# A change to a kernel

A Trainium2 kernel in raw Bass. Each change is traced through the code before it is run; then its result is given, and at the end why.

## The inputs

The reference program's inputs, by name, type and shape:

~~~text
L0_attn_a_h: float32 [8, 512, 128]
L0_attn_a_Wqvk: float32 [128, 384]
L0_attn_a_Wo: float32 [128, 128]
L0_attn_b_Wq: float32 [128, 128]
L0_attn_b_bq: float32 [128]
L0_attn_b_Wdown: float32 [128, 32]
L0_attn_b_bdown: float32 [32]
L0_attn_b_Wup: float32 [32, 256]
L0_attn_b_bup: float32 [256]
L0_attn_b_Wout: float32 [128, 128]
L0_attn_b_bout: float32 [128]
L0_ffn_gate_w: float32 [128, 24]
L0_ffn_gate_b: float32 [24]
L0_ffn_w1: float32 [24, 128, 512]
L0_ffn_b1: float32 [24, 512]
L0_ffn_w2: float32 [24, 512, 128]
L0_ffn_b2: float32 [24, 128]
~~~

## The kernel

This version passes the check below. Parts that the changes do not touch are left out, as marked.

~~~python
import math
from contextlib import ExitStack
import concourse.bass as bass
from concourse import mybir
F32 = mybir.dt.float32
BF16 = mybir.dt.bfloat16
I32 = mybir.dt.int32
ALU = mybir.AluOpType
ACT = mybir.ActivationFunctionType
AX = mybir.AxisListType
P = 128
D = 128
BATCH, SEQ = 8, 512
TILES = BATCH * SEQ // P
TPB = SEQ // P
H, HD = 16, 8
QUADS = H // 4
UNITS = BATCH * QUADS
STEPS = 10
LAG = 15
AHEAD = 6
SPLIT_AHEAD = 2
PT_SLOTS = 2 * STEPS
QS_RING, KT_RING, V_RING = 4, 4, 12
RING = 2 * TPB
EPS = 1e-5
NEG = -1e30
SLOTS = 6
HEADW = 64
HALF = 64
K48 = SLOTS * HD
LATENT = 32
NE, FF = 24, 512
FC = FF // P
GT = 4
# ... lines 36 to 46 left out
def hybrid_layer(nc, h, Wqvk, Wo, gate_w, gate_b, w1, w2pack, b1, b2, Wq, bq, Wdown, bdown, Wup, bup, Wout, bout, out):
    ctx = ExitStack()
    with ctx:
# ... lines 50 to 56 left out
        X = sb("X", [P, TILES, D])
        NHALF = sb("NHALF", [P, GT])
        ONE = sb("ONE", [P, 1])
        IDF = sb("IDF", [P, P])
# ... lines 61 to 65 left out
        WQ = sb("WQ", [D, 3 * D])
# ... lines 67 to 69 left out
        QK = sb("QK", [P, 2, 2, QUADS, TPB, 4 * HD])
        R1 = sb("R1", [P, 2, D])
        QS = sb("QS", [P, QS_RING, 4 * TPB, HEADW], BF16)
        KS = sb("KS", [P, 2, 4 * TPB, HEADW], BF16)
        QT = sb("QT", [P, 2, 2, TPB, P], BF16)
        QT2 = sb("QT2", [P, 2, 2, TPB, P], BF16)
        KT = sb("KT", [P, KT_RING, 2, TPB, P], BF16)
        V = sb("V", [P, V_RING, H, HD + 1])
        PX = sb("PX", [P, 2, 4, 4])
        NMP = sb("NMP", [P, 2, 2, TPB, 4])
# ... lines 80 to 82 left out
        RS = sb("RS", [P, 4 * TPB])
        WV = sb("WV", [P, TPB, D])
        WVT = sb("WVT", [D, TPB, P])
# ... lines 86 to 89 left out
        spent_wv = WV[:, :, :].rearrange("p t c -> p (t c)")
# ... lines 91 to 99 left out
        RSD = sb("RSD", [P, RING])
        SHIFT = sb("SHIFT", [P, RING])
# ... lines 102 to 104 left out
        SHG = sb("SHG", [P, GT])
# ... lines 106 to 149 left out
        f_pow = sem("f_pow")
        f_rstd = sem("f_rstd")
# ... lines 152 to 209 left out
        QKR = in_keys[:, 0:16 * D].rearrange("p (a b h d) -> p a b h d", a=RING, b=2, h=H)
        VB = spent_qk[:, 0:8 * D].rearrange("p (a h d) -> p a h d", a=RING, h=H)
        PROD = weights[:, 8 * FF:16 * FF].rearrange("p (a h g d) -> p a h g d", a=2, h=H, g=H)
        ATT = spent_qk[:, 12 * D:16 * D].rearrange("p (a h g) -> p a h g", a=2, h=H)
        AMX = sb("AMX", [P, 2, H])
        spent_qs = QS[:, :, :, :].rearrange("p r t c -> p (r t c)").bitcast(F32)
        PROD2 = [x.rearrange("p (g h d) -> p g h d", g=H, h=H) for x in (weights[:, 16 * FF:20 * FF], spent_qs)]
        ASUM = sb("ASUM", [P, H])
        ARS = sb("ARS", [P, 2, H])
# ... lines 219 to 243 left out
        banks = [ps(f"bank{i}", [P, SEQ]) for i in range(8)]
        psA, psB = banks[0:2], banks[2:4]
        psO, psM = banks[4], banks[5]
        psT = banks[6][:, :].bitcast(BF16).rearrange("p (g s t) -> p g s t", g=2, s=TPB)
        psG = banks[7]
# ... lines 249 to 255 left out
        psXI, psH, psY = banks[0:2], banks[2:4], banks[4:6]
        psP, psF, psS = banks[0:2], banks[2], banks[4:6]
        EX = [banks[i][:, 0:H * H].rearrange("p (h g) -> p h g", h=H) for i in (3, 6)]
        x_in = [sem(f"x_in{b}") for b in range(BATCH)]
        w_in = sem("w_in")
        const_a = sem("const_a")
        const_ready = sem("const_ready")
        xn_done = sem("xn_done")
        xT_done = sem("xT_done")
        xT_copied = sem("xT_copied")
        qkv_done = sem("qkv_done")
        qk_copied = sem("qk_copied")
# ... lines 268 to 281 left out
        nm_done = sem("nm_done")
        m_done = sem("m_done")
        scoresB_done = sem("scoresB_done")
        exp_done = sem("exp_done")
        pv_done = sem("pv_done")
        o_copied = sem("o_copied")
        oT_done = sem("oT_done")
        rs_done = sem("rs_done")
        wv_done = sem("wv_done")
        wvT_done = sem("wvT_done")
        wvT_copied = sem("wvT_copied")
        wo_done = sem("wo_done")
        x1_done = sem("x1_done")
        out_sent = sem("out_sent")
        const_v = sem("const_v")
        h_v = h.rearrange("b (t p) d -> p (b t) d", p=P)
        out_v = out.rearrange("b (t p) d -> p (b t) d", p=P)
        block = ctx.enter_context(nc.Block())
        def wait(eng, semaphore, n):
            if not isinstance(n, int) or n > 0:
                eng.wait_ge(semaphore, n)
        def exists(T):
            return not isinstance(T, int) or 0 <= T < TILES
        def routed(n):
            return not isinstance(n, int) or 0 <= n < TILES // GT
        STATS_J = {5: 0, 6: 1, 7: 2, 8: 3, 10: 4, 11: 5}
        NORM_J = {13: 0, 14: 1, 17: 2, 18: 3}
        TURN_J, COPY_J, SECOND_J, LOGITS_J, EXP_J, RANKS_J = 20, 21, 22, 23, 35, 36
        TOP_J = {24: 0, 25: 1, 26: 2, 27: 3, 28: 4, 29: 5, 30: 6, 31: 7, 32: 8, 33: 9, 34: 10, 35: 11}
        ROWS_J = {37: 0, 38: 1, 40: 2, 41: 3}
# ... lines 312 to 318 stand in the diff
        def ready(u):
            return min(max(u, 0), UNITS)
        def batches_added(u):
            return min(max((u - 2) // 4, 0), BATCH)
        def routes(n):
            return [(g, n - 40 * g - 60) for g in range(GROUPS) if 0 <= n - 40 * g - 60 < 80]
        def ffn_consts_pool(pool):
            pool.memset(UT[:, :], 1.0).then_inc(f_const, 1)
            pool.memset(ONESB[:, :], 1.0).then_inc(f_const, 1)
            pool.memset(ONES_E[:, :], 1.0).then_inc(f_const, 1)
            pool.memset(ONER[:, :], 1.0).then_inc(f_const, 1)
            pool.memset(XI[:, :, :], 0.0).then_inc(f_const, 1)
            pool.iota(IOTA_E[:, :], pattern=[[1, NE]], base=0, channel_multiplier=0,
                      allow_small_or_imprecise_dtypes=True).then_inc(f_const, 1)
            pool.iota(IOTA_J[:, :], pattern=[[0, 1]], base=0, channel_multiplier=1,
                      allow_small_or_imprecise_dtypes=True).then_inc(f_const, 1)
            pool.iota(RUN0[:, :], pattern=[[REGION, NE]], base=0, channel_multiplier=0,
                      allow_small_or_imprecise_dtypes=True).then_inc(f_const, 1)
            pool.iota(DEST[:, :, :], pattern=[[P, TILES], [TOKENS, 2]], base=0, channel_multiplier=1).then_inc(f_const, 1)
            pool.wait_ge(f_const, 9)
            pool.affine_select(out=UT[:, :], in_=UT[:, :], compare_op=ALU.is_gt, fill=0.0, base=0,
                               pattern=[[1, P]], channel_multiplier=-1).then_inc(f_const, 1)
            pool.iota(XI_I[:, :, D + 1], pattern=[[0, STEP]], base=NOWHERE, channel_multiplier=0).then_inc(f_const, 1)
        def empty_rows(sp, ph, c):
            places = rows_in.rearrange("(e r) w -> e r w", r=REGION)
            chunk = P * STEP
            for e in range(0, NE, 6):
                sp.dma_start(places[e:e + 6, c * chunk:(c + 1) * chunk, :].rearrange("e (p a) w -> p e (a w)", p=P),
                             XI[:, :, :].rearrange("p a w -> p (a w)").unsqueeze(1).broadcast_to([P, 6, STEP * ROW_W])
                             ).then_inc(f_empty[c], 16)
# ... lines 349 to 362 left out
        def tiles_at(x, T, count=1):
            return x[:, bass.ds(T, count), :]
        def row_at(x, T):
            return x[:, bass.ds(T, 1), :].rearrange("p a d -> p (a d)")
        def group_stats(dve, n, T0, par, i):
            if i == 0:
                wait(dve, f_var, n)
            if i < 2:
                for t in range(2 * i, 2 * i + 2):
                    a = dve.bn_stats(STAT[:, t, :], row_at(X, T0 + t))
                if i == 1:
                    a.then_inc(f_stat, 1)
            if i == 2:
                dve.wait_ge(f_stat, n + 1)
            if i >= 2:
                a = dve.bn_aggr(MEAN[:, par * GT + i - 2, :], STAT[:, i - 2, :])
            if i == 5:
                a.then_inc(f_var, 1)
# ... lines 381 to 388 left out
        def group_deviation(pool, n, par):
            group = slice(par * GT, (par + 1) * GT)
            deviation(pool, n, MEAN[:, group, :], RSD[:, group], SHIFT[:, group], f_var, f_pow, f_rstd)
# ... lines 392 to 400 left out
        def group_power(pool, n, par):
            group = slice(par * GT, (par + 1) * GT)
            power(pool, n, MEAN[:, group, :], RSD[:, group], SHIFT[:, group], f_eps, bf_pow, f_rstd)
# ... lines 404 to 407 left out
        def route_stats(dve, n, T0, i):
            if i == 0:
                wait(dve, r_var, n)
            if i < 2:
                for t in range(2 * i, 2 * i + 2):
                    a = dve.bn_stats(STG[:, t, :], row_at(X, T0 + t))
# ... lines 414 to 425 left out
        def route_normalize(act, n, par, T0, t):
# ... lines 427 to 429 left out
            a = act.activation(XG[:, par, t, 0, 0:D], row_at(X, T0 + t), ACT.Identity, scale=RSG[:, t:t + 1],
                               bias=SHG[:, t:t + 1])
# ... lines 432 to 436 left out
        def route_transpose(pe, n, par):
            pe.wait_ge(r_xg, n + 1)
            wait(pe, r_pos, n)
            for t in range(GT):
                mm = pe.transpose(psG[:, t * P:(t + 1) * P], XG[:, par, t, 0, 0:D], IDF[:, :])
            mm.then_inc(r_xT, 1)
        def route_copy(act, n):
            act.wait_ge(r_xT, n + 1)
            act.activation(XGT[:, :, :], psG[:, :].rearrange("p (t c) -> p t c", t=GT), ACT.Copy).then_inc(r_xTc, 1)
        def route_second(act, n, par):
            act.wait_ge(r_xg, n + 1)
            act.activation(XG[:, par, :, 1, 0:D], XG[:, par, :, 0, 0:D], ACT.Copy).then_inc(r_xg2, 1)
# ... lines 449 to 464 left out
        def route_top(dve, n, i):
# ... lines 466 to 470 left out
            if i in (1, 7):
                a = dve.tensor_reduce(TOP[:, k, :], LG[:, :, :], AX.X, ALU.max)
# ... lines 473 to 476 left out
            if i in (4, 10):
                a = dve.tensor_reduce(IDX[:, :], CAND[:, :, :], AX.X, ALU.min)
# ... lines 479 to 482 left out
            if i == 7:
                a = dve.tensor_reduce(TOP2, LG[:, :, :], AX.X, ALU.max)
# ... lines 485 to 501 left out
        def route_rows(dve, n, par, i):
# ... lines 503 to 517 left out
            if i == 2:
                for k in range(2):
                    c = dve.tensor_reduce(POSF[:, :, k], O1H[k][:, :, :], AX.X, ALU.add)
# ... lines 521 to 529 left out
        def keep_scaled(act, n, T0):
            act.wait_ge(r_more, n - GROUPS + 1)
            for t in range(GT):
                a = act.activation(row_at(X, T0 + t), row_at(X, T0 + t), ACT.Identity, scale=RSG1[:, t:t + 1], bias=SHG[:, t:t + 1])
            a.then_inc(r_xadd, 1)
        def route_keep(eng, n, par, T0):
            eng.tensor_tensor(tiles_at(X, T0, GT), tiles_at(X, T0, GT), XG[:, par, :, 0, 0:D], ALU.add).then_inc(r_xadd, 1)
# ... lines 537 to 548 left out
        def expert_tables(dve, ph):
# ... lines 550 to 559 left out
            link(dve.tensor_reduce(ERF[:, 0:1], CMP[:, :], AX.X, ALU.add))
            link(dve.tensor_tensor(CMP[:, :], CMP[:, :], TF[:, :], ALU.mult))
            link(dve.tensor_reduce(ERF[:, 1:2], CMP[:, :], AX.X, ALU.add))
# ... lines 563 to 602 left out
        def experts_sp(sp, ph):
# ... lines 604 to 625 left out
            def send_group(g):
                sp.wait_ge(f_done, GROUPS + g + 1)
                sp.dma_start(out_v[:, g * GT:(g + 1) * GT, :], X[:, g * GT:(g + 1) * GT, :]).then_inc(out_sent, 16)
# ... lines 629 to 658 left out
        def experts_act(act, ph):
# ... lines 660 to 663 left out
            def gelu(j, u):
                e = tile_number(j)
                act.wait_ge(f_up, base + j + 1)
                for c in range(FC):
                    a = act.activation(HT[:, u % 2, c, :], psH[u % 2][:, c * P:(c + 1) * P], ACT.Gelu,
                                       bias=B1[:, bass.ds(e * FC + c, 1)])
# ... lines 670 to 676 left out
        def experts_pe(pe, ph):
            base = ph * ROW_TILES
            def turn(j, u):
                pe.wait_ge(f_load[u], per_buffer(ph, j, 2))
                pe.transpose(psXI[u % 2][:, 0:P], XI[:, u, 0:D], IDF[:, :]).then_inc(f_xiT, 1)
# ... lines 682 to 704 left out
            for i in range(2):
                mm = pe.matmul(psG[0:1, i * P:i * P + ROW_TILES], ERF[:, i:i + 1], IDF[0:ROW_TILES, 0:ROW_TILES],
# ... lines 707 to 714 left out
        def combine(eng, ph, g, par):
            n = ph * GROUPS + g
            x = tiles_at(X, GT * g, GT)
# ... lines 718 to 754 left out
        def attb_pool(pool):
            def products(T, s):
                par, heads = s % 2, H // 4
# ... lines 758 to 760 left out
                for a in range(0, H, heads):
                    pool.tensor_tensor(PROD[:, par, a:a + heads], q[:, a:a + heads].unsqueeze(2).broadcast_to([P, heads, H, HD]),
                                       k.unsqueeze(1).broadcast_to([P, heads, H, HD]), ALU.mult).then_inc(b_prod, 1)
# ... lines 764 to 781 left out
        def attb_pe(pe):
            def turn_in(T, s):
                pe.wait_ge(b_xs, T + 1)
                wait(pe, b_v, T - 1)
                pe.transpose(psP[s % 2][:, 0:P], XS[:, s % 2, :], IDF[:, :]).then_inc(b_xsT, 1)
# ... lines 787 to 795 left out
            def turn_out(T, s):
                pe.wait_ge(b_wv, T + 1)
                wait(pe, b_x, T)
                pe.transpose(psF[:, 0:P], BWV[:, s % 2, :], IDF[:, :]).then_inc(b_wvT, 1)
# ... lines 800 to 803 left out
            def total(T, s, half):
# ... lines 805 to 807 left out
                for v in range(half * H // 2, (half + 1) * H // 2):
                    mm = pe.matmul(psS[s % 2][:, 0:D], IDF[:, :], PROD2[s % 2][:, v, :, :], start=(v == 0), stop=(v == H - 1))
# ... lines 810 to 833 left out
        def attb_act(act):
            def turned_in(T, s):
                act.wait_ge(b_xsT, T + 1)
                act.activation(XST[:, s % 2, :], psP[s % 2][:, 0:P], ACT.Copy).then_inc(b_xst, 1)
            def latents(T, s):
                act.wait_ge(b_ql, T + 1)
                act.activation(LT[0:LATENT, s % 2, :], psP[s % 2][0:LATENT, D:D + P], ACT.Identity, bias=BD_B[:, :]).then_inc(b_lat, 1)
            def copies(T, s):
                ps_ = psP[s % 2]
                kv = ps_[:, 2 * D:4 * D].rearrange("p (h c) -> p h c", h=H)
                act.wait_ge(b_kv, T + 1)
                wait(act, b_prod, 4 * (T - 7))
                act.activation(QKR[:, s, 0], ps_[:, 0:D].rearrange("p (h c) -> p h c", h=H), ACT.Copy, scale=float(HD) ** -0.5).then_inc(b_qk, 1)
                act.activation(QKR[:, s, 1], kv[:, :, 0:HD], ACT.Copy).then_inc(b_qk, 1)
                wait(act, b_p2, T - 7)
                act.activation(VB[:, s], kv[:, :, HD:2 * HD], ACT.Copy).then_inc(b_v, 1)
            def normalize(T, s, g):
                if s % GT == 0:
                    act.wait_ge(f_rstd, GROUPS + g + 1)
                act.activation(XS[:, s % 2, :], row_at(X, T), ACT.Identity, scale=RSD[:, s:s + 1],
                               bias=SHIFT[:, s:s + 1]).then_inc(b_xs, 1)
            def exps(T, s):
# ... lines 856 to 858 left out
                for h in range(H):
                    a = act.activation(EX[s % 2][:, h, :], ATT[:, s % 2, h, :], ACT.Exp, bias=AMX[:, s % 2, h:h + 1])
                a.then_inc(b_ex, 1)
            def slot(T, s, g):
# ... lines 863 to 872 left out
                if exists(T - 2):
                    act.wait_ge(b_wvT, T - 1)
                    act.activation(BWVT[:, s % 2, :], psF[:, 0:P], ACT.Copy).then_inc(b_wvt, 1)
# ... lines 876 to 888 left out
        def attb_dve(dve):
            def tile_at(x, T):
                return x[:, bass.ds(T, 1), :].rearrange("p a d -> p (a d)")
            def slot(T, s, g):
                V = (s - 1) % RING
                if exists(T):
                    dve.wait_ge(b_prod, 4 * (T + 1))
                    wait(dve, b_ex, T - 1)
                    dve.tensor_reduce(ATT[:, s % 2], PROD[:, s % 2], AX.X, ALU.add).then_inc(b_att, 1)
                if exists(T):
                    dve.wait_ge(b_att, T + 1)
                    dve.tensor_reduce(AMX[:, s % 2, :], ATT[:, s % 2], AX.X, ALU.max, negate=True).then_inc(b_max, 1)
                if exists(T - 3):
                    dve.wait_ge(b_o, T - 2)
                    dve.tensor_tensor(tile_at(X, T - 3), tile_at(X, T - 3), psF[:, 0:D], ALU.add).then_inc(b_x, 1)
                if exists(T - 1):
                    dve.wait_ge(b_ex, T)
                    dve.tensor_reduce(ASUM[:, :], EX[V % 2], AX.X, ALU.add).then_inc(b_red2, 1)
                    wait(dve, b_sum, T - 2)
                    dve.tensor_tensor(PROD2[V % 2],
                                      EX[V % 2].rearrange("p h g -> p g h").unsqueeze(3).broadcast_to([P, H, H, HD]),
                                      VB[:, V].unsqueeze(2).broadcast_to([P, H, H, HD]), ALU.mult).then_inc(b_p2, 1)
                    dve.wait_ge(b_red2, T)
                    wait(dve, b_wv, T - 2)
                    dve.reciprocal(ARS[:, V % 2, :], ASUM[:, :]).then_inc(b_rs, 1)
                if exists(T - 2):
# ... lines 915 to 917 left out
                    dve.tensor_tensor(BWV[:, s % 2, :].rearrange("p (h d) -> p h d", h=H),
                                      psS[s % 2][:, 0:D].rearrange("p (h d) -> p h d", h=H),
                                      ARS[:, s % 2, :].unsqueeze(2).broadcast_to([P, H, HD]), ALU.mult).then_inc(b_wv, 1)
# ... lines 921 to 923 left out
                if s % GT == 1 and 1 <= g + 2 < GROUPS:
                    if g + 2 == 1:
                        combine(dve, 0, 1, 1)
                    dve.wait_ge(f_done, g + 3)
                    dve.wait_ge(b_xs, max(GT * (g + 1), 0))
                    for i in range(6):
                        group_stats(dve, GROUPS + g + 2, GT * (g + 2), g % 2, i)
                    add_eps(dve, GROUPS + g + 2, MEAN[:, g % 2 * GT:g % 2 * GT + GT, :], f_var, f_eps)
                if s % GT == 1 and routed(g - 1):
                    dve.wait_ge(b_x, GT * (g - 1) + 2)
                    route_stats(dve, GROUPS + g - 1, GT * (g - 1), 0)
                if s % GT == 2 and routed(g - 2):
                    for i in range(6):
                        route_top(dve, GROUPS + g - 2, i)
                if s % GT == 2 and routed(g - 1):
                    dve.wait_ge(b_x, GT * g)
                    for i in range(1, 6):
                        route_stats(dve, GROUPS + g - 1, GT * (g - 1), i)
                    add_eps(dve, GROUPS + g - 1, MEG, r_var, r_eps)
                if s % GT == 0 and routed(g - 2):
                    keep_more(dve, GROUPS + g - 2)
                if s % GT == 3 and routed(g - 2):
                    for i in range(6, 12):
                        route_top(dve, GROUPS + g - 2, i)
            combine(dve, 0, 0, 0)
            dve.wait_ge(f_done, 1)
            for i in range(6):
                group_stats(dve, GROUPS, 0, 0, i)
            add_eps(dve, GROUPS, MEAN[:, 0:GT, :], f_var, f_eps)
            over_eights(slot)
# ... lines 954 to 963 stand in the diff
                             w2pack[a:a + W2_EXPERTS, :, :].rearrange("e p n -> p e n")).then_inc(w2_in, 16)
            sp.dma_start(B1[:, :], b1).then_inc(w2_in, 16)
            attb_load(sp)
            sp.dma_start(B2R[:, :], b2.broadcast_to([P, NE * D])).then_inc(b2_in, 16)
            experts_sp(sp, 0)
            experts_sp(sp, 1)
            sp.wait_ge(out_sent, 16 * GROUPS)
        def split_parts(pool, u):
            q, k = (QK[:, u // QUADS % 2, i, u % QUADS].rearrange("p t (h d) -> p (t h) d", d=HD) for i in range(2))
            qs, ks = (m[:, :, 0:K48].rearrange("p h (c d) -> p h c d", c=SLOTS) for m in (QS[:, u % QS_RING], KS[:, u % 2]))
            rq, rk = (R1[:, i, :].rearrange("p (h d) -> p h d", h=H) for i in range(2))
            def spread(x, n):
                return x.unsqueeze(2).broadcast_to([P, H, n, HD])
            def ones(n):
                return ONE[:, :].unsqueeze(2).unsqueeze(3).broadcast_to([P, H, n, HD])
            pool.wait_ge(qk_copied, TPB * (u // QUADS + 1))
            wait(pool, q2T_done, u - QS_RING + 1)
            wait(pool, kT_done, u - 1)
            pool.tensor_tensor(qs[:, :, 0:3, :], spread(q, 3), ones(3), ALU.mult).then_inc(hi_done, 1)
            pool.tensor_tensor(ks[:, :, 2:5, :], spread(k, 3), ones(3), ALU.mult).then_inc(hi_done, 1)
            pool.wait_ge(hi_done, 2 * u + 2)
            pool.tensor_tensor(rq, q, qs[:, :, 2, :], ALU.subtract).then_inc(r1_done, 1)
            pool.tensor_tensor(rk, k, ks[:, :, 2, :], ALU.subtract).then_inc(r1_done, 1)
            pool.wait_ge(r1_done, 2 * u + 2)
            pool.tensor_tensor(qs[:, :, 3:6:2, :], spread(rq, 2), ones(2), ALU.mult).then_inc(mid_done, 1)
            pool.tensor_tensor(ks[:, :, 0:6:5, :], spread(rk, 2), ones(2), ALU.mult).then_inc(mid_done, 1)
            pool.wait_ge(mid_done, 2 * u + 2)
            pool.tensor_tensor(qs[:, :, 4, :], rq, qs[:, :, 5, :], ALU.subtract).then_inc(parts_done, 1)
            pool.tensor_tensor(ks[:, :, 1, :], rk, ks[:, :, 5, :], ALU.subtract).then_inc(parts_done, 1)
        def normalize(pool, T):
            r = T % RING
            if T % GT == 0:
                pool.wait_ge(f_rstd, T // GT + 1)
            wait(pool, xT_done, T)
            pool.tensor_scalar(XN[:, :], row_at(X, T), MEAN[:, r, 0:1], RSD[:, r:r + 1], ALU.subtract,
                               ALU.mult).then_inc(xn_done, 1)
        @block.gpsimd
        def _(pool):
            pool.memset(NHALF[:, :], -0.5).then_inc(const_a, 1)
            pool.memset(ONE[:, :], 1.0).then_inc(const_a, 1)
            pool.memset(IDF[:, :], 0.0).then_inc(const_a, 1)
            pool.memset(IDB[:, :], 0.0).then_inc(const_a, 1)
            pool.memset(LA[:, :, :], 0.0).then_inc(const_a, 1)
# ... lines 1007 to 1019 stand in the diff
                                   channel_multiplier=by_row).then_inc(const_ready, 1)
                count[0] += 1
            halves = (slice(0, HALF), slice(HALF, P))
            pool.wait_ge(const_ready, count[0])
            for rows in halves:
                mark(RA[rows, :], HALF, ALU.is_ge, NEG, 0, -1, 1)
                mark(RB[rows, :], HALF, ALU.is_ge, NEG, 0, 1, -1)
                for half in range(2):
                    mark(LA[rows, half, :], P, ALU.not_equal, 1.0, HALF * half, -1, 1)
                    mark(LB[rows, half, :], P, ALU.not_equal, 1.0, HALF * half, -1, 1)
            pool.wait_ge(const_ready, count[0])
            for half in range(2):
                pool.memset(LA[:, half, HALF * half + HALF - 1:HALF * half + HALF], 0.0).then_inc(const_ready, 1)
                pool.memset(LB[:, half, HALF * half:HALF * half + 1], 0.0).then_inc(const_ready, 1)
                count[0] += 2
            pool.wait_ge(const_ready, count[0])
            for rows in halves:
                mark(RA[rows, :], HALF, ALU.not_equal, NEG, 1 - HALF, 0, 1)
                mark(LA[rows, 1, 0:HALF], HALF, ALU.not_equal, 1.0, 1 - HALF, 0, 1)
# ... lines 1039 to 1052 stand in the diff
                for g in range(GROUPS):
                    if u == 4 * g + 8:
                        route_numbers(pool, g, g % 2, GT * g)
                    if u == 4 * g + 11:
                        route_settle(pool, g)
                    if u == 4 * g + 12 and g < GROUPS - 1:
                        route_keep(pool, g, g % 2, GT * g)
                    if u - 4 * g in SENDS:
                        route_send(pool, g, g % 2, SENDS[u - 4 * g])
            route_keep(pool, GROUPS - 1, (GROUPS - 1) % 2, GT * (GROUPS - 1))
            experts_pool(pool, 0)
            attb_pool(pool)
            experts_pool(pool, 1)
        @block.tensor
        def _(pe):
            def rows_of(j):
                return slice(HEADW * (j % 2), HEADW * (j % 2) + HEADW)
            def x_transpose(T):
                u = T - AHEAD
                pe.wait_ge(xn_done, T + 1)
                wait(pe, wv_done, ready(u - 2))
                wait(pe, x1_done, batches_added(u))
                wait(pe, v_copied, T)
                pe.transpose(psM[:, 0:P], XN[:, :], IDF[:, :]).then_inc(xT_done, 1)
            def project(T):
                pe.wait_ge(xT_copied, T + 1)
                pe.matmul(psM[:, 0:3 * D], XT[:, :], WQ[:, :], start=True, stop=True).then_inc(qkv_done, 1)
            def transposes(src, done):
                for g in range(2):
                    for t in range(TPB):
                        mm = pe.transpose(psT[:, g, t, :], src[:, 4 * t + 2 * g:4 * t + 2 * g + 2, :], IDB[:, :])
                mm.then_inc(done, 1)
            def q_transposes(u):
# ... lines 1086 to 1088 left out
                transposes(QS[:, u % QS_RING], qT_done)
            def k_transposes(u):
                pe.wait_ge(qT_copied, u + 1)
                transposes(KS[:, u % 2], kT_done)
            def q2_transposes(u):
                pe.wait_ge(m_done, u + 1)
                pe.wait_ge(kT_copied, ready(u + 2))
                transposes(QS[:, u % QS_RING], q2T_done)
# ... lines 1097 to 1102 left out
            def scoresA(n, u, k):
                bank = psA[n % 2]
# ... lines 1105 to 1107 left out
                if k < 4:
                    parts, diagonals = [(k, 3, 0)], bank[:, 384:512].unsqueeze(1)
                elif k < 8:
                    parts, diagonals = [(k - 4, 2, 0), (k - 4, 0, 384)], bank[:, 256:512].rearrange("p (m t) -> p m t", m=2)
                else:
                    parts, diagonals = [(k - 8, 1, 0), (k - 6, 1, 256)], bank[:, :].rearrange("p (m t) -> p m t", m=2)[:, :, P:2 * P]
                for i, (j, t, at) in enumerate(parts):
                    rows = slice(HEADW * (j % 2), HEADW * (j % 2) + K48)
                    pe.matmul(bank[:, at:at + (t + 1) * P], QT[rows, u % 2, j // 2, t, :],
                              KT[rows, u % KT_RING, j // 2, 0:t + 1, :], start=(i == 0), stop=False, skip_group_check=True)
                mask(diagonals, rows_of(k), LA, RA, diagonals.shape[1], scoresA_done)
            def scoresB(m, u, k):
                bank = psB[m % 2]
# ... lines 1121 to 1123 left out
                if k < 4:
                    parts, diagonals = [(k, 0, 0)], bank[:, 0:P].unsqueeze(1)
                elif k < 8:
                    parts, diagonals = [(k - 4, 1, 0), (k - 4, 3, 384)], bank[:, :].rearrange("p (m t) -> p m t", m=4)[:, 0:4:3, :]
                else:
                    parts, diagonals = [(k - 8, 2, 0), (k - 6, 2, 256)], bank[:, :].rearrange("p (m t) -> p m t", m=2)[:, :, 0:P]
                for i, (j, t, at) in enumerate(parts):
                    rows = slice(HEADW * (j % 2), HEADW * (j % 2) + K48 + 2)
                    pe.matmul(bank[:, at:at + (TPB - t) * P], KT[rows, u % KT_RING, j // 2, t, :],
                              QT2[rows, u % 2, j // 2, t:TPB, :], start=(i == 0), stop=False, skip_group_check=True)
                mask(diagonals, rows_of(k), LB, RB, diagonals.shape[1], scoresB_done)
            def pv(u, piece):
                T0, slot0 = u // QUADS * TPB, u % 2 * STEPS
                pe.wait_ge(exp_done, STEPS * u + (4, 4, 8, 10)[piece])
                if piece == 0:
                    pe.wait_ge(v_copied, T0 + TPB)
                    wait(pe, o_copied, u)
                for t, q0, q1 in (((0, 0, 256),), ((0, 256, 512),), ((1, 128, 512),), ((3, 384, 512), (2, 256, 512)))[piece]:
                    for j in range(4):
# ... lines 1143 to 1150 left out
                        mm = pe.matmul(psO[32 * j:32 * j + HD + 1, q0:q1], V[:, (T0 + t) % V_RING, 4 * (u % QUADS) + j, :], p_,
# ... lines 1152 to 1154 left out
            def o_transposes(u):
                pe.wait_ge(o_copied, u + 1)
                pe.wait_ge(v_copied, ready(u + 2 + AHEAD + 1))
                wait(pe, x1_done, batches_added(u + 2))
                wait(pe, wv_done, u)
                for t in range(TPB):
                    mm = pe.transpose(psM[:, t * P:(t + 1) * P], OS[:, u % 2, t * P:(t + 1) * P], IDF[:, :])
                mm.then_inc(oT_done, 1)
            def wv_transposes(b):
                pe.wait_ge(wv_done, QUADS * (b + 1))
                for t in range(TPB):
                    mm = pe.transpose(psM[:, t * P:(t + 1) * P], WV[:, t, :], IDF[:, :])
                mm.then_inc(wvT_done, 1)
            def out_project(b):
                pe.wait_ge(wvT_copied, b + 1)
                for t in range(TPB):
                    mm = pe.matmul(psM[:, t * P:(t + 1) * P], WVT[:, t, :], WO[:, :], start=True, stop=True)
                mm.then_inc(wo_done, 1)
            def slot(n, u, k):
                if unit(u):
                    scoresA(n, u, k)
                if 0 <= n - LAG < STEPS * UNITS:
                    scoresB(n - LAG, (n - LAG) // STEPS, (n - LAG) % STEPS)
                if unit(u - 2) and k in (0, 2, 4, 7):
                    pv(u - 2, (0, 2, 4, 7).index(k))
                if k == 1 and u % 4 == 2 and 0 <= (u - 6) // 4 < BATCH:
                    wv_transposes((u - 6) // 4)
                if k == 1 and unit(u - 1):
                    q2_transposes(u - 1)
                if k == 3 and unit(u + 1):
                    q_transposes(u + 1)
                if k == 3 and u % 4 == 2 and 0 <= (u - 6) // 4 < BATCH:
                    out_project((u - 6) // 4)
                if k == 5 and exists(u + AHEAD):
                    x_transpose(u + AHEAD)
                if k == 5 and unit(u + 1):
                    k_transposes(u + 1)
                if k == 6 and exists(u + AHEAD):
                    project(u + AHEAD)
                if k == 9 and unit(u - 2):
                    o_transposes(u - 2)
                for g, j in routes(n):
                    if j == TURN_J:
                        route_transpose(pe, g, g % 2)
                    if j == LOGITS_J:
# ... lines 1200 to 1210 stand in the diff
            pe.wait_ge(b_w_in, 16 * 8)
            pe.wait_ge(f_y, ROW_TILES)
            attb_pe(pe)
            pe.wait_ge(b_x, TILES)
            experts_pe(pe, 1)
        @block.scalar
        def _(act):
# ... lines 1218 to 1231 stand in the diff
            def kT_copy(u):
                act.wait_ge(kT_done, u + 1)
                act.activation(KT[:, u % KT_RING], psT, ACT.Copy).then_inc(kT_copied, 1)
            def exps(m, u, k):
                if k == 0:
                    wait(act, pv_done, u - 1)
                act.wait_ge(scoresB_done, m + 1)
                act.activation(PT[:, m % PT_SLOTS, :], psB[m % 2][:, :], ACT.Exp, scale=float(D) ** -0.5).then_inc(exp_done, 1)
            def o_copy(u):
                act.wait_ge(pv_done, u + 1)
                wait(act, oT_done, u - 1)
                act.activation(OS[:, u % 2, :], psO[:, :], ACT.Copy).then_inc(o_copied, 1)
            def wvT_copy(b):
                act.wait_ge(wvT_done, b + 1)
                act.activation(WVT[:, :, :], psM[:, :].rearrange("p (t c) -> p t c", t=TPB), ACT.Copy).then_inc(wvT_copied, 1)
            def slot(n, u, k):
                if 0 <= n - LAG < STEPS * UNITS:
                    exps(n - LAG, (n - LAG) // STEPS, (n - LAG) % STEPS)
                if k == 1 and u % 4 == 2 and 0 <= (u - 6) // 4 < BATCH:
                    wvT_copy((u - 6) // 4)
                if k == 3 and unit(u + 1):
                    qT_copy(u + 1)
                if k == 5 and exists(u + AHEAD):
                    xT_copy(u + AHEAD)
# ... lines 1256 to 1262 stand in the diff
                    if j in NORM_J:
                        route_normalize(act, g, g % 2, GT * g, NORM_J[j])
                    if j == COPY_J:
                        route_copy(act, g)
                    if j == SECOND_J:
# ... lines 1268 to 1273 stand in the diff
            attb_act(act)
            experts_act(act, 1)
        @block.vector
        def _(dve):
            def q2T_copy(u):
                dve.wait_ge(q2T_done, u + 1)
                dve.tensor_copy(QT2[:, u % 2], psT).then_inc(q2T_copied, 1)
            def maxes(n, u, k):
                bank, par = psA[n % 2], u % 2
                dve.wait_ge(scoresA_done, n + 1)
                if k < 4:
                    a = dve.tensor_reduce(NM[:, par, 3, k:k + 1], bank[:, :], AX.X, ALU.max, negate=True)
                elif k < 8:
                    a = dve.tensor_reduce(PX[:, par, k - 4, :], bank[:, :].rearrange("p (m t) -> p m t", m=4), AX.X, ALU.max)
                else:
                    a = dve.tensor_reduce(NM[:, par, 1, k - 8:4:2], bank[:, :].rearrange("p (m t) -> p m t", m=2), AX.X, ALU.max,
                                          negate=True)
                a.then_inc(max_done, 1)
            def m_parts(u):
                par, qs = u % 2, QS[:, u % QS_RING]
                m = NM[:, par].rearrange("p t h -> p (t h)")
                dve.wait_ge(max_done, STEPS * (u + 1))
                dve.tensor_reduce(NM[:, par, 2, :], PX[:, par, :, 0:3], AX.X, ALU.max, negate=True)
                dve.tensor_reduce(NM[:, par, 0, :], PX[:, par, :, 3:4], AX.X, ALU.max, negate=True).then_inc(nm_done, 1)
                dve.wait_ge(nm_done, u + 1)
                dve.wait_ge(qT_done, u + 1)
                dve.tensor_reduce(qs[:, :, K48], m.unsqueeze(2), AX.X, ALU.max).then_inc(m_hi_done, 1)
                dve.wait_ge(m_hi_done, 2 * u + 1)
                dve.tensor_reduce(NMH[:, par].rearrange("p t h -> p (t h)"), qs[:, :, K48:K48 + 1], AX.X, ALU.max,
                                  negate=True).then_inc(m_hi_done, 1)
                dve.wait_ge(m_hi_done, 2 * u + 2)
                with nc.allow_low_precision(reason="the rest of the maximum behind its first bf16 part"):
                    dve.tensor_reduce(qs[:, :, K48 + 1], NMP[:, par].rearrange("p i t h -> p (t h) i"), AX.X,
                                      ALU.add).then_inc(m_done, 1)
            def weigh(u):
                q = u % QUADS
                o = psM[:, :].rearrange("p (t j c) -> p t j c", t=TPB, j=4)
                rs = RS[:, :].rearrange("p (t j) -> p t j", t=TPB)
                dve.wait_ge(oT_done, u + 1)
                dve.reciprocal(rs, o[:, :, :, HD]).then_inc(rs_done, 1)
                dve.wait_ge(rs_done, u + 1)
                if q == 0:
                    wait(dve, wvT_done, u // QUADS)
                dve.tensor_tensor(WV[:, :, 32 * q:32 * q + 32].rearrange("p t (j d) -> p t j d", j=4), o[:, :, :, 0:HD],
                                  rs.unsqueeze(3).broadcast_to([P, TPB, 4, HD]), ALU.mult).then_inc(wv_done, 1)
            def add_attention(b):
                dve.wait_ge(wo_done, b + 1)
                dve.tensor_tensor(tiles_at(X, TPB * b, TPB), tiles_at(X, TPB * b, TPB),
                                  psM[:, :].rearrange("p (t c) -> p t c", t=TPB), ALU.add).then_inc(x1_done, 1)
            def slot(n, u, k):
                if k == 0 and unit(u - 3):
                    weigh(u - 3)
                if k == 2 and unit(u - 1):
                    q2T_copy(u - 1)
                if k == 4 and u % 4 == 2 and 0 <= (u - 6) // 4 < BATCH:
                    add_attention((u - 6) // 4)
                if unit(u):
                    maxes(n, u, k)
                if k == 9 and unit(u):
                    m_parts(u)
                for g in range(2, GROUPS):
                    j = n - STEPS * (4 * g - 9)
                    if j in LN_J:
                        if j == 2:
                            dve.wait_ge(x_in[g], 16)
                        if j == 5:
                            dve.wait_ge(f_rstd, g - 1)
                            dve.wait_ge(xn_done, GT * (g - 1))
                        group_stats(dve, g, GT * g, g % 2, LN_J[j])
                for g, j in routes(n):
                    if j in STATS_J:
                        if j == 5:
                            dve.wait_ge(x1_done, g + 1)
                        route_stats(dve, g, GT * g, STATS_J[j])
                    if j in TOP_J:
                        route_top(dve, g, TOP_J[j])
                    if j in ROWS_J:
                        route_rows(dve, g, g % 2, ROWS_J[j])
# ... lines 1352 to 1361 stand in the diff
            dve.wait_ge(b_const, 2)
            over_steps(slot)
            expert_tables(dve, 0)
            experts_dve(dve, 0)
            dve.wait_ge(e_link, E_LINKS)
            attb_dve(dve)
            expert_tables(dve, 1)
            experts_dve(dve, 1)
            for g in range(GROUPS):
                combine(dve, 1, g, g % len(f_yc[1]))
_OUTS = [((BATCH, SEQ, D), 'float32')]
def kernel(**inputs):
    import numpy as _np
    import concourse.bacc as _bacc
    from concourse import mybir as _mybir
    from concourse.bass_utils import run_bass_kernel_spmd as _run
    nc = _bacc.Bacc("TRN2", target_bir_lowering=False, num_devices=1)
    w1, w2, b1 = (_np.asarray(inputs[f"L0_ffn_{n}"]) for n in ("w1", "w2", "b1"))
    given = {
        "h": inputs["L0_attn_a_h"],
        "Wqvk": inputs["L0_attn_a_Wqvk"],
        "Wo": inputs["L0_attn_a_Wo"],
        "gate_w": inputs["L0_ffn_gate_w"],
        "gate_b": _np.asarray(inputs["L0_ffn_gate_b"]).reshape(1, NE),
        "w1": w1,
        "w2pack": w2.reshape(NE, FC, P, D).transpose(0, 2, 1, 3).reshape(NE, P, FC * D),
        "b1": b1.reshape(NE, FC, P).transpose(2, 0, 1).reshape(P, NE * FC),
        "b2": _np.asarray(inputs["L0_ffn_b2"]).reshape(1, NE * D),
        "Wq": inputs["L0_attn_b_Wq"],
        "bq": _np.asarray(inputs["L0_attn_b_bq"]).reshape(1, D),
# ... lines 1392 to 1409 left out
~~~

## The check

Each version is built for the chip and then run in the instruction-level simulator with its race detector on. The run must end, and the outputs must be finite and agree with the reference within bounds. A version can fail by a data race, a semaphore race, a deadlock, NaN or inf, wrong values, a read of memory that it has not written, or a refusal by the build. The simulator fills memory that was never written with NaN and refuses most reads of bytes that still belong to an earlier tile.

## Change 1, to the kernel above

~~~diff
--- before.py
+++ after.py
@@ -312,7 +312,7 @@
         SENDS = {11: ((0, 0), (0, 1), (1, 0)), 12: ((1, 1), (2, 0)), 13: ((2, 1), (3, 0), (3, 1))}
         LN_J = {2: 0, 4: 1, 5: 2, 6: 3, 8: 4, 10: 5}
         def over_steps(slot):
-            for n in range(-(AHEAD + 1) * STEPS, (UNITS + 9) * STEPS):
+            for n in range((TPB - AHEAD) * STEPS, (UNITS + 9) * STEPS):
                 slot(n, n // STEPS, n % STEPS)
         def unit(u):
             return 0 <= u < UNITS
@@ -954,10 +954,13 @@
             dve.wait_ge(b_x, TILES)
         @block.sync
         def _(sp):
-            for b in range(BATCH):
+            def load_batch(b):
                 sp.dma_start(X[:, b * TPB:(b + 1) * TPB, :], h_v[:, b * TPB:(b + 1) * TPB, :]).then_inc(x_in[b], 16)
+            load_batch(0)
             sp.dma_start(WQ[:, :], Wqvk).then_inc(w_in, 16)
             sp.dma_start(WO[:, :], Wo).then_inc(w_in, 16)
+            for b in range(1, BATCH):
+                load_batch(b)
             ffn_consts_sp(sp)
             for a in range(0, NE, W2_EXPERTS):
                 sp.dma_start(W2[:, a:a + W2_EXPERTS, :],
@@ -1007,13 +1010,13 @@
             pool.memset(LB[:, :, :], 0.0).then_inc(const_a, 1)
             pool.memset(RA[:, :], 0.0).then_inc(const_a, 1)
             pool.memset(RB[:, :], 0.0).then_inc(const_a, 1)
-            pool.memset(QS[:, :, :, :], 0.0).then_inc(const_a, 1)
-            pool.memset(KS[:, :, :, 0:K48 + 2], 1.0).then_inc(const_a, 1)
-            pool.memset(KS[:, :, :, K48 + 2:HEADW], 0.0).then_inc(const_a, 1)
-            pool.wait_ge(const_a, 11)
+            pool.wait_ge(const_a, 8)
             for m in (IDF, IDB):
                 pool.affine_select(out=m[:, :], in_=m[:, :], compare_op=ALU.not_equal, fill=1.0, base=0,
                                    pattern=[[-1, P]], channel_multiplier=1).then_inc(const_ready, 1)
+            ffn_consts_pool(pool)
+            group_deviation(pool, 0, 0)
+            pool.wait_ge(f_rstd, 1)
             count = [2]
             def mark(x, width, op, fill, base, step, by_row):
                 pool.affine_select(out=x, in_=x, compare_op=op, fill=fill, base=base, pattern=[[step, width]],
@@ -1039,14 +1042,14 @@
                 mark(RB[rows, :], HALF, ALU.not_equal, NEG, 0, 0, 1)
                 mark(LB[rows, 0, HALF:P], HALF, ALU.not_equal, 1.0, 0, 0, 1)
             pool.wait_ge(const_ready, count[0])
-            ffn_consts_pool(pool)
-            for u in range(-AHEAD - 1, UNITS + 10):
+            pool.wait_ge(const_v, 5)
+            for u in range(TPB - AHEAD - 1, UNITS + 10):
                 if unit(u + SPLIT_AHEAD):
                     split_parts(pool, u + SPLIT_AHEAD)
                 for g in range(GROUPS):
                     if u == 4 * g + 7:
                         route_deviation(pool, g)
-                    if u == max(4 * g - 8, -AHEAD - 1):
+                    if g > 0 and u == max(4 * g - 8, TPB - AHEAD - 1):
                         group_deviation(pool, g, g % 2)
                 if exists(u + AHEAD + 1):
                     normalize(pool, u + AHEAD + 1)
@@ -1200,11 +1203,20 @@
                         route_logits(pe, g)
                     if j == RANKS_J:
                         route_ranks(pe, g)
+            def first_batch():
+                pe.wait_ge(const_ready, 2)
+                for T in range(TPB):
+                    pe.wait_ge(xn_done, T + 1)
+                    pe.transpose(psM[:, T * P:(T + 1) * P], WV[:, T, :], IDF[:, :]).then_inc(xT_done, 1)
+                pe.wait_ge(w_in, 32)
+                for T in range(TPB):
+                    pe.wait_ge(xT_copied, T + 1)
+                    pe.matmul(banks[T][:, 0:3 * D], WVT[:, T, :], WQ[:, :], start=True, stop=True).then_inc(qkv_done, 1)
+            first_batch()
             pe.wait_ge(f_const, 11)
             pe.wait_ge(f_w_in, 32)
             pe.wait_ge(const_ready, 26)
-            pe.wait_ge(w_in, 32)
-            pe.wait_ge(const_v, 2)
+            pe.wait_ge(const_v, 5)
             over_steps(slot)
             pe.wait_ge(x1_done, BATCH)
             experts_pe(pe, 0)
@@ -1218,14 +1230,26 @@
             def xT_copy(T):
                 act.wait_ge(xT_done, T + 1)
                 act.activation(XT[:, :], psM[:, 0:P], ACT.Copy).then_inc(xT_copied, 1)
-            def qkv_copy(T):
+            def qkv_copy(T, bank):
                 b = T // TPB
                 act.wait_ge(qkv_done, T + 1)
                 wait(act, parts_done, 2 * QUADS * (b - 1))
                 act.activation(QK[:, b % 2, :, :, T % TPB, :],
-                               psM[:, :].rearrange("p (i q c) -> p i q c", i=4, q=QUADS)[:, 0:3:2], ACT.Copy).then_inc(qk_copied, 1)
-                act.activation(V[:, T % V_RING, :, 0:HD], psM[:, D:2 * D].rearrange("p (h d) -> p h d", h=H),
+                               bank[:, :].rearrange("p (i q c) -> p i q c", i=4, q=QUADS)[:, 0:3:2], ACT.Copy).then_inc(qk_copied, 1)
+                act.activation(V[:, T % V_RING, :, 0:HD], bank[:, D:2 * D].rearrange("p (h d) -> p h d", h=H),
                                ACT.Copy).then_inc(v_copied, 1)
+            def first_batch():
+                act.wait_ge(x_in[0], 16)
+                act.wait_ge(f_rstd, 1)
+                for T in range(TPB):
+                    act.activation(WV[:, T, :], row_at(X, T), ACT.Identity, scale=RSD[:, T:T + 1],
+                                   bias=SHIFT[:, T:T + 1]).then_inc(xn_done, 1)
+                act.wait_ge(xT_done, TPB)
+                for T in range(TPB):
+                    act.activation(WVT[:, T, :], psM[:, T * P:(T + 1) * P], ACT.Copy).then_inc(xT_copied, 1)
+                act.wait_ge(const_v, 2)
+                for T in range(TPB):
+                    qkv_copy(T, banks[T])
             def qT_copy(u):
                 act.wait_ge(qT_done, u + 1)
                 act.activation(QT[:, u % 2], psT, ACT.Copy).then_inc(qT_copied, 1)
@@ -1256,7 +1280,7 @@
                 if k == 5 and unit(u + 1):
                     kT_copy(u + 1)
                 if k == 6 and exists(u + AHEAD):
-                    qkv_copy(u + AHEAD)
+                    qkv_copy(u + AHEAD, psM)
                 if k == 7 and unit(u - 2):
                     o_copy(u - 2)
                 for g, j in routes(n):
@@ -1268,6 +1292,7 @@
                         route_second(act, g, g % 2)
                     if j == EXP_J:
                         route_exp(act, g)
+            first_batch()
             over_steps(slot)
             experts_act(act, 0)
             act.wait_ge(b_w_in, 16 * 8)
@@ -1352,10 +1377,15 @@
             dve.memset(psO[:, :], 0.0).then_inc(const_v, 1)
             dve.memset(V[:, :, :, HD], 1.0).then_inc(const_v, 1)
             dve.memset(LT[LATENT:LATENT + 1, :, :], 1.0).then_inc(b_const, 1)
-            for g in range(2):
-                dve.wait_ge(x_in[g], 16)
-                for i in range(6):
-                    group_stats(dve, g, GT * g, g, i)
+            dve.wait_ge(x_in[0], 16)
+            for i in range(6):
+                group_stats(dve, 0, 0, 0, i)
+            dve.memset(QS[:, :, :, :], 0.0).then_inc(const_v, 1)
+            dve.memset(KS[:, :, :, 0:K48 + 2], 1.0).then_inc(const_v, 1)
+            dve.memset(KS[:, :, :, K48 + 2:HEADW], 0.0).then_inc(const_v, 1)
+            dve.wait_ge(x_in[1], 16)
+            for i in range(6):
+                group_stats(dve, 1, GT, 1, i)
             dve.wait_ge(f_w_in, 32)
             dve.wait_ge(f_const, 11)
             dve.tensor_copy(RUN[:, :], RUN0[:, :]).then_inc(b_const, 1)
~~~

### Trace

1. Hunks in order.
- `over_steps` starts at (4-6)*10 = -20 instead of -70.
- SP: batch 0, then `WQ`/`WO`, then batches 1..7.
- Pool: three `QS`/`KS` memsets removed, `const_a` wait 11 becomes 8. `ffn_consts_pool` and `group_deviation(pool, 0, 0)` move ahead of the marks. The loop starts at u = -3 behind `const_v` 5, and group 0 is skipped in it.
- PE: `first_batch` uses `psM`, `WV`, `WVT`, `banks[0..3]`; `const_v` wait 2 becomes 5.
- ACT: `first_batch`, and `qkv_copy` takes a bank.
- DVE: `QS`/`KS` memsets between the statistics of groups 0 and 1.

2. Are the tiles covered exactly once? `first_batch` does T = 0..3 on ACT and PE. At n = -20, u = -2; at k = 5 `x_transpose(u + AHEAD)` is T = 4. Pool at u = -3 calls `normalize(4)`. The last trips keep their old bounds. Work dropped for u = -7..-3: `unit(u+1)` is false there, group statistics for g = 2 begin at n = -10 + 2 = -8, and routes start at n = 60. Nothing else is lost. Pool deviations: g = 1 at max(-4, -3) = -3, g = 2 at 0. `split_parts(0)` is at u = -2, inside the range.

3. Constants on Pool. The memsets are NHALF, ONE, IDF, IDB, LA, LB, RA, RB: eight, matching `const_a` 8. `const_ready` reaches 2 by IDF and IDB. Can marks fill in for those two when PE waits for 2? Pool waits `const_ready` at `count[0]` = 2 before the first mark, so no. The total is 2 + 12 + 4 + 8 = 26, as PE waits. `f_const` still counts 9 then 11.

4. Does the start deadlock? DVE begins with memsets, then `x_in[0]`, supplied by SP's first DMA. It raises `f_var` to 1 without waiting on Pool. Pool passes `f_const` by its own work, then `group_deviation(0)` takes `f_var` and raises `f_rstd` to 1. ACT waits `x_in[0]` and `f_rstd` 1, and raises `xn_done` 1..4. PE needs `const_ready` 2 (already raised) and `xn_done`, and gives `xT_done` 4. ACT copies, giving `xT_copied`. PE needs `w_in` 32, whose two DMAs wait on nothing. ACT needs `const_v` 2, DVE's first two memsets. No cycle. DVE's later `f_const` 11 wait is met before Pool ever waits for DVE, and `const_v` 5 comes after only group 0's statistics.

5. Who writes `SHIFT[:, 0:4]` before ACT reads it as bias? `group_deviation` passes `SHIFT[:, group]` and `f_rstd` to `deviation`, whose body is left out. Attention B's `normalize` reads the same pair after `f_rstd`, though there through `power`. `route_normalize` reads `SHG` as bias, and `route_deviation` is left out too. The printed call names the output and the signal; no printed line shows otherwise. The value scale*x + shift is the form that attention B already uses.

6. `xn_done` now has two incrementers. Could Pool's increment for T = 4 meet PE's wait for 4? `normalize(4)` runs `wait(pool, xT_done, T)` with T = 4, and PE's fourth transpose follows its wait for `xn_done` 4. Thus Pool's increment follows all of ACT's. The `xT_done` increments are all PE's; `xT_copied`, `qk_copied` and `v_copied` are all ACT's.

7. PSUM in `first_batch`. The four transposes fill columns 0..511 of bank 5. ACT reads only after `act.wait_ge(xT_done, TPB)`, so PE and ACT do not meet there. The matmul for T writes `banks[T]`, columns 0..383, while ACT reads bank 5; later ACT reads `banks[T]` after `qkv_done` T+1 while PE writes a higher bank. DVE touches only `psO`, bank 4. The Trainium skill puts collisions per bank and quadrant, and every simultaneous pair here is in different banks. 384 fp32 columns fit one bank, and the moving operand is 384 wide. The copy reads i = 0 and 2 plus 128..255, so columns 384..511 are not read unwritten.

8. Do later uses of banks 0..3 race with the last copies? PE's next write is `x_transpose(4)`, behind `wait(pe, v_copied, T)` with 4, so every later PE write follows ACT's last read of `banks[3]`. Score matmuls open with `start=(i == 0)`, clear the bits of the whole bank and rewrite 512 columns, for example 384 + 128 at k = 4. Stale bits from the projections do no harm.

9. `WV` and `WVT` as scratch. `WV[:, T, :]` is [128,128] fp32, `WVT` likewise, legal for ACT output and PE operands. PE waits for `xn_done` before reading `WV` and `xT_copied` before `WVT`. `weigh(0)` writes `WV` at u = 3 after `oT_done` 1, which PE raises long after; `wvT_copy` writes `WVT` after `wvT_done`. The alias `spent_wv` has users among left-out lines; its name says after use, and nothing printed puts one early.

10. `QS`/`KS` memsets on DVE. Pool writes them first in `split_parts(0)`, behind `pool.wait_ge(const_v, 5)`. PE waits for 5 as well. ACT's wait for 2 covers `psO` and the ones column of `V`, DVE's first two incrementing memsets on a strict FIFO queue. bf16 memsets into SBUF are legal on VectorE.

11. Reuse of the statistics. `group_stats(1)` waits `f_var` 1 before overwriting `STAT`. For g = 2, MEAN's first half is rewritten at j = 5 after `f_rstd` 1 and `xn_done` 4. RSD and SHIFT's first half are rewritten by Pool at u = 0. ACT's reads of them finished before `xT_done` 4, for which Pool waited in `normalize(4)`. So the reader's move from Pool to ACT is covered.

12. First steady trip. `normalize(4)` needs `f_rstd` 2, from `group_deviation(1)` in the same u = -3, earlier in the loop body; DVE gives `f_var` 2 after `x_in[1]`. `split_parts(0)` needs `qk_copied` 4, supplied by ACT's first batch. `qkv_copy(4, psM)` has b = 1, so its `parts_done` wait is 0, and it writes the other half of `QK`. `xT_copy(4)` waits `xT_done` 5 and is the first write of `XT`.

13. SP order: each batch keeps its own `x_in[b]`, and the readers of X name it or follow `f_var`. WQ and WO are both covered by 32.

14. No fault was found in the printed lines. The riskiest access is ACT's read of `RSD` and `SHIFT` across engines: closed before it by `act.wait_ge(f_rstd, 1)` and, for the overwrite, by `wait(pool, xT_done, T)`. Left-out aliases of `WV` and the body of `deviation` carry the remaining doubt. The forecast is that the version passes.

Verdict before the run: it passes the check (chance of passing: 88 in 100).

### Result

The version passed the check. It also gave the right result on a Trainium2 chip.

## Why change 1 passed

A near version failed with a data race:

~~~text
RaceCondition: Serialization hazard (Pool instruction with Q7 core 4 reading SBUF partitions 64-79 then Pool instruction with Q7 core 0 reading SBUF partitions 64-79): the earlier instruction is Pool instruction #30 and engine Pool is only synchronized with Pool instructions through #29 when the current instruction issues; two Q7 cores both reading, or both writing, the same 16 SBUF partitions at the same time can corrupt data and hang the Pool engine (seen on trn2 hardware). Make the Pool engine wait for the earlier instruction's completion before it issues the current one.
Earlier instruction:
[cut]
~~~

From that version to this one:

~~~diff
--- before.py
+++ after.py
@@ -1017,4 +1017,5 @@
             ffn_consts_pool(pool)
             group_deviation(pool, 0, 0)
+            pool.wait_ge(f_rstd, 1)
             count = [2]
             def mark(x, width, op, fill, base, step, by_row):
~~~

The place most easily broken is the seam on Pool between `group_deviation(pool, 0, 0)` and the marks. The change moved the deviation ahead of them. The deviation's operands, such as `RSD[:, group]`, span 128 partitions from 0, so core 4 serves partitions 64-79. The marks for `slice(HALF, P)` start at partition 64, so there core 0 serves 64-79.

The near version, lacking `pool.wait_ge(f_rstd, 1)`, failed on exactly that pair of cores: instruction #30 was unsynchronized, with Pool synchronized only through #29. Likely #30 is the deviation's last Pool instruction, which raises `f_rstd`, and the later one is a mark with `rows` at 64; the message names neither and the body of `deviation` is left out. The remaining wait, `pool.wait_ge(const_ready, count[0])` at 2, covers the `IDF` and `IDB` selects and says nothing of the deviation.

The deciding rule comes from the message: two Q7 cores must not both read, or both write, the same 16 partitions at once. The Trainium skill's GPSIMD page adds that consecutive Pool instructions are no barrier between cores. In the kernel before the change no deviation stood before the marks, and `const_a` 11 and `const_ready` waits covered the Pool work there.

The trace in hindsight. The forecast was right, but the trace missed the risk that the near version shows. Step 1 does not list `pool.wait_ge(f_rstd, 1)` on Pool, and step 3 checks the marks only for the count of `const_ready`, not for which core serves which partitions. Step 14 names ACT's read of `RSD` and `SHIFT` as riskiest and closes it with ACT's own wait, a different line. Steps 6, 7 and 10 soundly close `xn_done`, the banks and the moved memsets. Steps 5, 9 and 14 leaned on the left-out `deviation` body and aliases; the pass in the simulator and the right result on the chip found no fault there.

To carry over. When Pool work on all 128 partitions is moved in front of Pool instructions that start at partition 64, check that a wait on Pool itself, or an explicit drain there, covers the moved work's completion first; a wait on ACT alone for the same semaphore does not order Pool.
